# A change to a kernel

A Trainium2 kernel in raw Bass. Each change is traced through the code before it is run; then its result is given, and at the end why.

## The inputs

The reference program's inputs, by name, type and shape:

~~~text
x: float32 [12500, 32]
src: int32 [412500]
dst: int32 [412500]
edge_type_86: int32 [412500]
L0_gnn_attn_w: float32 [64]
L1_gnn_weight: float32 [16, 32, 32]
L1_gnn_w_comp: float32 [86, 16]
L1_gnn_self_loop_weight: float32 [32, 32]
L1_gnn_A1_w: float32 [32, 32]
L1_gnn_A1_b: float32 [32]
L1_gnn_A2_w: float32 [32, 32]
L1_gnn_A2_b: float32 [32]
L1_gnn_rel_emb: float32 [86, 32]
~~~

## The kernel

This version passes the check below. Parts that the changes do not touch are left out, as marked.

~~~python
from contextlib import ExitStack
import concourse.bass as bass
from concourse import mybir
fp32 = mybir.dt.float32
bf16 = mybir.dt.bfloat16
u32 = mybir.dt.uint32
ALU = mybir.AluOpType
ACT = mybir.ActivationFunctionType
AX = mybir.AxisListType
P = 128
N, D, E = 12500, 32, 412500
RELS, BASES = 86, 16
J = 98
NP = P * J
K = 62
GROUPS = 52
T = K * GROUPS
EP = P * T
EB = 512
NEB = EP // EB
SB = 14
SH = SB // 2
PAIRS = GROUPS // 2
F0 = D + 2
W0 = D + 3
RP = RELS // 2
HD = D // 2
W1 = D + 1 + HD
CN = 2 * D + RELS
JC = 2 * GROUPS
CHUNKS = 7
TB = 3
JQ = J // CHUNKS
WC = RELS * D + CN
PB = 512 // D
BIG = 1.0e38
FAR = 4.0e6
SLOPE = 0.01
EPS = 1e-5
assert E <= EP and T * (P - 1) < E and N <= NP and EP % EB == 0 and J % SB == 0
class Order:
    def __init__(self, engine, sem):
        self.engine, self.sem, self.base, self.count, self.per = engine, sem, 0, 0, None
    def done(self, ins):
        ins.then_inc(self.sem, 1)
        self.count += 1
        self.engine.wait_ge(self.sem, self.base + self.count)
    def enter(self, iteration, per):
        self.start, self.per = self.count, per
        self.base, self.count = self.start + iteration * per, 0
    def leave(self, iterations):
        assert self.count == self.per, (self.count, self.per)
        self.base, self.count = 0, self.start + iterations * self.per
def build(nc, x, src, dst, etype, attn_w, weight, w_comp, self_w, a1_w, a1_b, a2_w, a2_b, rel_emb, out):
    def dram(name, shape, dt=fp32):
        return nc.dram_tensor(name, shape, dt, kind="Internal").ap()
# ... lines 57 to 71 left out
    with ExitStack() as ctx:
        def sb(name, shape, dt=fp32):
            return ctx.enter_context(nc.sbuf_tensor(name, shape, dt))
        def sem(name):
            return ctx.enter_context(nc.semaphore(name))
        cont = sb("same_dst_as_before", [P, T])
        sdst_e = sb("dst_score_of_edge", [P, JC * D])
        curr = sdst_e[:, :].rearrange("p (j c) -> p j c", c=D)
# ... lines 80 to 95 left out
        wself = sb("self_loop_weights", [D, D])
        wattn = sb("attention_weights", [P, 2 * D])
        ident = sb("identity", [P, P])
# ... lines 99 to 111 left out
        idx = sb("edge_row_index", [P, 2, K], u32)
# ... lines 113 to 116 left out
        prev, cnt, full, thr, cbase, cedge, y0init, mnew, mcar, e1, e2, cneg = (one[:, i:i + 1] for i in range(12))
        ylast = sb("last_y_hat", [P, D])
        odd = sb("even_odd", [P, 2, 2 * K])
# ... lines 120 to 123 left out
        AW = 25800
        arena = sb("arena", [P, AW])
        def view(at, shape, dt=None):
            n = 1
            for s in shape:
# ... lines 129 to 139 left out
        place_at = [0]
        def take(shape, dt=None):
            v = view(place_at[0], shape, dt)
            n = 1
            for size in shape:
                n *= size
            place_at[0] += n
            return v
        srci, eti, dsti, dstf = (view(i * T, [T], dt) for i, dt in enumerate((u32, u32, u32, None)))
        samples = view(4 * T, [NEB])
        junk = sdst_e[:, 0:T]
        blocks = view(4 * T + NEB, [SB, EB])
        par = view(4 * T + NEB, [T, 2])
        rowi = eti
        z0 = view(0, [T])
        place_at[0] = 0
        g0 = view(4 * T + NEB + SB * EB, [2, K, F0])
        r0 = take([2, K, W0])
        b0 = take([K, D + 1])
        e0 = take([K])
        el0 = take([K])
        neg0 = take([K])
        tm0 = take([K])
        m0 = take([2, K + 1])
        d0 = take([2 * K])
        x0 = take([2 * K])
        ct = take([3 * P])
        cy = take([P])
        cn = take([P])
        cd = take([2 * P])
        cf = take([P])
        tb = view(0, [TB, RP * 2, W1])
        place_at[0] = TB * RELS * W1
        hsp = take([J + 1, P], bf16)
        hT = take([TB, P], bf16)
        xs = take([TB, D])
        xc = zeros[:, 0:JQ * D].rearrange("p (j c) -> p j c", c=D)
        sq = zeros[:, JQ * D:2 * JQ * D].rearrange("p (j c) -> p j c", c=D)
        place_at[0] = 0
        g1 = take([2, K, 2 * W1])
        z1 = take([2, K, D])
        m1 = take([K, 2, D])
        r1 = take([2, K, D])
        lg = take([K])
        th = take([K])
        av = take([K])
        aw = take([K, 2])
        pr = h[:, :, :].rearrange("p j c -> p (j c)")[:, 0:K * 2 * (HD + 1)].rearrange(
            "p (k a c) -> p k a c", a=2, c=HD + 1)
        ms = agg[:, :, :].rearrange("p j c -> p (j c)")[:, 0:K * D].rearrange("p (k c) -> p k c", c=D)
        cs = take([2, D])
        cT = take([2, P])
        ct1 = take([2 * P])
        cn1 = take([P])
        ps = ctx.enter_context(nc.psum_tensor("ps", [P, 8, 512], fp32))
        s_in = sem("s_in")
        s_x = sem("s_x")
        s_w = sem("s_w")
        s_pool_init = sem("s_pool_init")
        s_set = sem("s_set")
        s_v = sem("s_v")
        s_dstf = sem("s_dstf")
        s_dst_d = sem("s_dst_d")
        s_prev = sem("s_prev")
        s_last_d = sem("s_last_d")
# ... lines 205 to 222 left out
        s_zero1_d = sem("s_zero1_d")
        s_z0_d = sem("s_z0_d")
        s_z0 = sem("s_z0")
        s_y0init = sem("s_y0init")
        s_idx0 = [sem(f"s_idx0_{i}") for i in range(2)]
        s_g0 = [sem(f"s_g0_{i}") for i in range(2)]
        s_g0_free = sem("s_g0_free")
        s_d0 = sem("s_d0")
        s_x0 = sem("s_x0")
        s_r0 = sem("s_r0")
        s_r0_d = [sem(f"s_r0_d{i}") for i in range(2)]
        s_r0_free = sem("s_r0_free")
        s_cin = sem("s_cin")
        s_ct = sem("s_ct")
        s_cd = sem("s_cd")
        s_cx = sem("s_cx")
        s_cback = sem("s_cback")
        s_cb = sem("s_cb")
        s_crow = sem("s_crow")
# ... lines 242 to 263 left out
        s_yhat_d = sem("s_yhat_d")
        s_z1_d = sem("s_z1_d")
        s_yinit = sem("s_yinit")
        s_idx1 = [sem(f"s_idx1_{i}") for i in range(2)]
        s_g1 = [sem(f"s_g1_{i}") for i in range(2)]
        s_g1_free = sem("s_g1_free")
        s_z1 = [sem(f"s_z1_{i}") for i in range(2)]
        s_odd = [sem(f"s_odd{i}") for i in range(2)]
        s_lg = sem("s_lg")
        s_th = sem("s_th")
        s_r1 = sem("s_r1")
        s_r1_d = [sem(f"s_r1_d{i}") for i in range(2)]
        s_r1_free = sem("s_r1_free")
        s_cs = sem("s_cs")
        s_ctp = sem("s_ctp")
        s_cT = sem("s_cT")
        s_cmm = sem("s_cmm")
        s_curr = sem("s_curr")
        s_agg1 = [sem(f"s_agg1_{i}") for i in range(J // JQ)]
        s_out = sem("s_out")
        s_out_d = sem("s_out_d")
        SEG = -(-J // CHUNKS // TB) * TB
        SEGS = [SEG] * (CHUNKS - 1) + [J - SEG * (CHUNKS - 1)]
# ... lines 287 to 290 left out
        def edges(ap, lo, hi):
            return ap[lo * T:hi * T].rearrange("(p t) -> p t", t=T)
        def nodes(ap, lo, hi):
            return ap[lo * J:hi * J, :].rearrange("(p j) c -> p j c", j=J)
        def spread(ap, shape):
            return ap.unsqueeze(len(ap.shape)).to_broadcast(shape)
        block = ctx.enter_context(nc.Block())
        @block.sync
        def _(sp):
# ... lines 300 to 315 left out
            for b in range(2):
                sp.dma_start(idx[:, b, :], src_c[:, b * K:(b + 1) * K]).then_inc(s_idx0[b], 16)
            sp.wait_ge(s_feat0, 1)
            sp.dma_start(feat0_d.rearrange("(p j) c -> p j c", j=J), agg[:, :, 0:F0]).then_inc(s_feat0_d, 16)
# ... lines 320 to 325 left out
            sp.dma_start(prev[1:P, :], dst_chunks[0:P - 1, T - 1:T],
                         allow_slow_non_contiguous=True).then_inc(s_prev, 16)
            sp.dma_start(last_d.rearrange("(k c) -> k c", c=1),
                         dst_d.rearrange("(k e) c -> k (e c)", e=EB)[:, EB - 1:EB],
                         allow_slow_non_contiguous=True).then_inc(s_last_d, 16)
            sp.wait_ge(s_last_d, 16)
            sp.dma_start(samples, last_d.partition_broadcast(P)).then_inc(s_samples, 16)
# ... lines 333 to 339 left out
            sp.dma_start(a1b[:, D:D + 1], a1_b.rearrange("(a b) -> a b", b=1)).then_inc(s_w, 16)
            sp.dma_start(wself[:, :], self_w).then_inc(s_w, 16)
            for i, (w, bias) in enumerate(((a1_w, a1_b), (a2_w, a2_b))):
                at = RELS * D + i * D
# ... lines 344 to 364 left out
            sp.wait_ge(s_end_d, 32)
            sp.dma_start(start[:, :], end_d[0:NP].rearrange("(p j) -> p j", j=J)).then_inc(s_start, 16)
            row_c = row_d.rearrange("(p t) c -> p (t c)", t=T)
            sp.wait_ge(s_z0_d, 16 * J)
            sp.dma_start(z0, z0_d.rearrange("(p t) c -> p (t c)", t=T)).then_inc(s_z0, 16)
            z1_h = z1_d.rearrange("(p k t) c -> p k (t c)", p=P, t=K // 2)
            r0_c = r0_d.rearrange("(p t) c -> p t c", t=T)
            def store0(b, g, turn):
                sp.wait_ge(s_r0, g + 1)
                sp.dma_start(r0_c[:, bass.ds(g * K, K), :], r0[:, b, :, :]).then_inc(s_r0_d[b], 16)
                sp.wait_ge(s_r0_d[b], 16 * turn)
                sp.sem_inc(s_r0_free, 1)
                sp.dma_start(z1_h[:, bass.ds(g * 2, 2), :], zeros[:, :].unsqueeze(1).to_broadcast([P, 2, K * D // 2])) \
                    .then_inc(s_zero1_d, 16)
            with sp.Fori(0, PAIRS - 1) as it:
                for b in range(2):
                    store0(b, 2 * it + b, it + 1)
                    sp.dma_start(idx[:, b, :], src_c[:, bass.ds((2 * it + b + 2) * K, K)]).then_inc(s_idx0[b], 16)
            for b in range(2):
                store0(b, GROUPS - 2 + b, PAIRS)
            for b in range(2):
                sp.wait_ge(s_g0[b], 16 * K * PAIRS)
                sp.dma_start(idx[:, b, :], row_c[:, b * K:(b + 1) * K]).then_inc(s_idx1[b], 16)
            t_j = table_d.rearrange("(p j r) c -> p j (r c)", j=J, r=RP)
            def store_table(b, n):
                sp.wait_ge(s_ev_act, 6 * n + 12)
                sp.wait_ge(s_ev_dve, 4 * n + 8)
                sp.dma_start(t_j[:, bass.ds(n, 1), :].rearrange("p a c -> p (a c)"),
                             tb[:, b, :, :].rearrange("p r c -> p (r c)")).then_inc(s_tb[b], 16)
            store_table(0, 0)
# ... lines 395 to 408 left out
            def load1(b, at):
                sp.dma_start(z1[:, b, :, :], z1_c[:, bass.ds(at, K), :]).then_inc(s_z1[b], 16)
            def load_odd(b, at):
                sp.dma_start(odd[:, b, :], odd_c[:, bass.ds(at * 2, 2 * K)]).then_inc(s_odd[b], 16)
            def store1(b, g, turn):
                sp.wait_ge(s_r1, g + 1)
                sp.dma_start(r1_c[:, bass.ds(g * K, K), :], r1[:, b, :, :]).then_inc(s_r1_d[b], 16)
                sp.wait_ge(s_r1_d[b], 16 * turn)
                sp.sem_inc(s_r1_free, 1)
            for b in range(2):
                load1(b, b * K)
                load_odd(b, b * K)
            with sp.Fori(0, PAIRS - 1) as it:
                for b in range(2):
                    sp.wait_ge(s_g1[b], 16 * K * (it + 1))
                    sp.dma_start(idx[:, b, :], row_c[:, bass.ds((2 * it + b + 2) * K, K)]).then_inc(s_idx1[b], 16)
                    sp.wait_ge(s_lg, 2 * it + b + 1)
                    load1(b, (2 * it + b + 2) * K)
                    store1(b, 2 * it + b, it + 1)
                    load_odd(b, (2 * it + b + 2) * K)
            for b in range(2):
                store1(b, GROUPS - 2 + b, PAIRS)
            stores = 0
            for q in range(J // JQ):
                sp.wait_ge(s_out, q + 1)
                at = slice(q * JQ, (q + 1) * JQ)
# ... lines 435 to 443 left out
            sp.wait_ge(s_out_d, stores * 16)
            sp.wait_ge(s_zero1_d, 16 * GROUPS)
            sp.wait_ge(s_feat0_d, 16)
            sp.wait_ge(s_sdst_d, 16)
# ... lines 448 to 451 left out
        def _(pool):
            def gather(tile, table, index, done):
                pool.indirect_dma_start(tile, None, table, bass.IndirectOffsetOnAxis(ap=index, axis=0)) \
                    .then_inc(done, 16)
            pool.iota(nid_u[:, :], [[1, J]], base=0, channel_multiplier=J).then_inc(s_pool_init, 1)
            pool.iota(cbase_u[:, :], [[0, 1]], base=0, channel_multiplier=T).then_inc(s_pool_init, 1)
            pool.memset(ident[:, :], 0.0).then_inc(s_pool_init, 1)
            pool.wait_ge(s_pool_init, 3)
            pool.affine_select(out=ident[:, :], in_=ident[:, :], compare_op=ALU.not_equal, fill=1.0,
# ... lines 461 to 482 left out
            with pool.Fori(1, PAIRS) as it:
                for b in range(2):
# ... lines 485 to 487 left out
                    for k in range(K):
                        gather(g0[:, b, k, :], feat0_d, idx[:, b, k:k + 1], s_g0[b])
            def fix(rows, width, all_stored, turn):
                pool.wait_ge(all_stored, GROUPS + 2)
                gather(crow[:, 0:width], rows, cedge_u[:, 0:1], s_crow)
                pool.wait_ge(s_cfix, turn)
                pool.indirect_dma_start(rows, bass.IndirectOffsetOnAxis(ap=cedge_u[:, 0:1], axis=0),
                                        cfix[:, 0:width], None).then_inc(s_cfix_d, 16)
                pool.wait_ge(s_cfix_d, 16 * turn)
            fix(r0_d, W0, s_r0_free, 1)
            for j in range(J):
                gather(agg[:, j, :], r0_d, last[:, j:j + 1], s_agg0[j // JQ])
            pool.wait_ge(s_zero1_d, 16 * GROUPS)
            for j in range(J):
                if j == SEG * (CHUNKS - 2):
# ... lines 503 to 523 left out
        def _(act):
            act.wait_ge(s_sqrt_in, 1)
            act.activation(curr[:, 0:J, :], agg[:, :, 0:D], ACT.Square).then_inc(s_sq, 1)
            act.wait_ge(s_sqrt_in, 2)
            act.activation(rstd[:, :], small[:, :], ACT.Sqrt).then_inc(s_sqrt, 1)
            act.wait_ge(s_pool_init, 4)
            act.activation(identb[:, :], ident[:, :], ACT.Copy).then_inc(s_identb, 1)
            act.wait_ge(s_wps, 1)
            per = 5
            for q in range(0, D, per):
                n = min(per, D - q)
                act.activation(wall[0:D, 0:RELS * D].rearrange("i (r o) -> i o r", o=D)[:, q:q + n, :],
                               ps[0:D, q // per, 0:n * RELS].rearrange("i (o r) -> i o r", r=RELS),
                               ACT.Copy).then_inc(s_wrel, 1)
            act.activation(wall[:, RELS * D + 2 * D:WC], ps[0:D + 1, 7, 0:RELS], ACT.Copy).then_inc(s_wrel, 1)
            with act.Fori(0, GROUPS) as g:
                act.wait_ge(s_d0, g + 1)
                act.activation(x0, d0, ACT.Exp).then_inc(s_x0, 1)
            act.wait_ge(s_cd, 1)
            act.activation(cd[0:D + 1, :], cd[0:D + 1, :], ACT.Exp).then_inc(s_cx, 1)
            act.wait_ge(s_ce, 1)
            act.activation(one[:, 9:11], one[:, 9:11], ACT.Exp).then_inc(s_cex, 1)
            def root(c):
                at = slice(c * JQ, (c + 1) * JQ)
                act.wait_ge(s_sqrt_in, 3 + c)
                act.activation(rstd[:, at], small[:, at], ACT.Sqrt).then_inc(s_sqrt, 1)
            root(0)
            root(1)
            act.sem_inc(s_ev_act, 6)
            def take_transposed(b):
                act.activation(hT[:, b, :], ps[:, 7, 0:2 * P], ACT.Copy).then_inc(s_hT, 1)
            act.wait_ge(s_tp, 1)
            take_transposed(0)
            def slot(n, b):
                act.wait_ge(s_tp, n + 2)
                act.wait_ge(s_pnode, n + 1)
                take_transposed((b + 1) % TB)
                act.wait_ge(s_tb_free, n + 1)
                for q in (0, 2, 4):
                    act.wait_ge(s_pbank, 6 * n + q + 1)
                    act.activation(tb[:, b, q * PB:(q + 1) * PB, 0:D],
                                   ps[:, q, :].rearrange("p (r c) -> p r c", c=D),
                                   ACT.Copy).then_inc(s_ev_act, 1)
                act.wait_ge(s_pnode, n + 2)
                act.activation(xs[:, b, :], ps[:, 6, 0:D], ACT.Copy).then_inc(s_ev_act, 1)
                act.activation(tb[:, b, :, D], ps[:, 6, 2 * D:CN], ACT.Copy).then_inc(s_ev_act, 1)
                act.activation(yhat[:, bass.ds(n, 1), :].rearrange("p a c -> p (a c)"), ps[:, 6, D:2 * D],
                               ACT.Copy).then_inc(s_ev_act, 1)
            for c in range(CHUNKS):
                if 1 <= c < CHUNKS - 1:
                    root(c + 1)
                if c == CHUNKS - 2:
                    act.wait_ge(s_h1, CHUNKS)
                    act.dma_start(h1_d.rearrange("(p j) c -> p j c", j=J), h[:, :, :]).then_inc(s_h1_d, 16)
                with act.Fori(0, SEGS[c] // TB) as it:
                    for u in range(TB):
                        slot(SEG * c + TB * it + u, u)
                for u in range(SEGS[c] % TB):
                    slot(SEG * c + SEGS[c] // TB * TB + u, u)
            act.wait_ge(s_hl, 16 * J)
            with act.Fori(0, GROUPS) as g:
                act.wait_ge(s_lg, g + 1)
                act.activation(th, lg, ACT.Tanh, scale=float(D) ** -0.5).then_inc(s_th, 1)
                for i in range(2):
                    act.activation(cs[:, i, :], curr[:, bass.ds(2 * g + i, 1), :].rearrange("p a c -> p (a c)"),
                                   ACT.Copy).then_inc(s_cs, 1)
                act.wait_ge(s_ctp, g + 1)
                act.activation(cT[0:D, :, :].rearrange("c i p -> c (i p)"), ps[0:D, 4, 0:2 * P],
                               ACT.Copy).then_inc(s_cT, 1)
                act.wait_ge(s_cmm, g + 1)
                act.nop(nofuse=True)
                act.activation(curr[:, bass.ds(2 * g, 2), :].rearrange("p a c -> p (a c)"), ps[:, 5, 0:2 * D],
                               ACT.Copy).then_inc(s_curr, 1)
        @block.tensor
        def _(pe):
            pe.wait_ge(s_w, 160)
            bas = basis.rearrange("b (i o) -> b i o", o=D)
            for q in range(D):
                nc.tensor.matmul(ps[0:D, q // 5, q % 5 * RELS:(q % 5 + 1) * RELS], bas[:, :, q], comp_t[:, :],
                                 start=True, stop=True)
            nc.tensor.matmul(ps[0:D + 1, 7, 0:RELS], a1b[:, :], rel_t[:, :], start=True, stop=True) \
                .then_inc(s_wps, 1)
            pe.wait_ge(s_pool_init, 4)
            pe.wait_ge(s_wrel, 8)
            pe.wait_ge(s_cin, 1)
            for i in range(3):
                ins = nc.tensor.transpose(ps[0:D + 1, 0, i * P:(i + 1) * P], cin[:, i, :], ident[:, :])
            ins.then_inc(s_ct, 1)
            pe.wait_ge(s_cback, 1)
            nc.tensor.transpose(ps[:, 1, 0:D + 1], cn[0:D + 1, :], ident[0:D + 1, 0:D + 1])
            nc.tensor.transpose(ps[:, 1, D + 1:2 * D + 2], cy[0:D + 1, :], ident[0:D + 1, 0:D + 1]) \
                .then_inc(s_cb, 1)
            pe.wait_ge(s_h1, 1)
            pe.wait_ge(s_identb, 1)
            pe.wait_ge(s_wplaced, 9 * 16)
            def transpose_slot(n):
                parts = hsp[:, bass.ds(n, 1), :].rearrange("p a c -> p (a c)")
                for i in range(2):
                    ins = nc.tensor.matmul(ps[:, 7, i * P:(i + 1) * P], parts[:, i * P:(i + 1) * P], identb[:, :],
                                           start=True, stop=True)
                ins.then_inc(s_tp, 1)
            transpose_slot(0)
            pe.nop(nofuse=True).then_inc(s_pnode, 1)
            def slot(n, b):
                pe.wait_ge(s_hT, n + 1)
                pe.nop(nofuse=True)
                transpose_slot(n + 1)
                for q in range(6):
                    if q % 2 == 0:
                        pe.wait_ge(s_ev_act, 6 * n + q // 2 + 1)
                    else:
                        pe.wait_ge(s_ev_dve, 4 * n + q // 2 + 1)
                    cols = min(PB, RELS - q * PB) * D
                    at = slice(q * 512, q * 512 + cols)
                    nc.tensor.matmul(ps[:, q, 0:cols], hT[:, b, 0:P], wa[:, at], start=True, stop=False)
                    nc.tensor.matmul(ps[:, q, 0:cols], hT[:, b, P:2 * P], wb[:, at], start=False, stop=True) \
                        .then_inc(s_pbank, 1)
                pe.wait_ge(s_ev_act, 6 * n + 6)
                at = slice(RELS * D, WC)
                nc.tensor.matmul(ps[:, 6, 0:CN], hT[:, b, 0:P], wa[:, at], start=True, stop=False)
                nc.tensor.matmul(ps[:, 6, 0:CN], hT[:, b, P:2 * P], wb[:, at], start=False, stop=False)
                nc.tensor.matmul(ps[:, 6, 0:CN], ones3[:, :], wbias[:, :], start=False, stop=True) \
                    .then_inc(s_pnode, 1)
            for c in range(CHUNKS):
                pe.wait_ge(s_h1, min(c + 2, CHUNKS))
                with pe.Fori(0, SEGS[c] // TB) as it:
                    for u in range(TB):
                        slot(SEG * c + TB * it + u, u)
                for u in range(SEGS[c] % TB):
                    slot(SEG * c + SEGS[c] // TB * TB + u, u)
            with pe.Fori(0, GROUPS) as g:
                pe.wait_ge(s_cs, 2 * g + 2)
                for i in range(2):
                    ins = nc.tensor.transpose(ps[0:D, 4, i * P:(i + 1) * P], cs[:, i, :], ident[:, :])
                ins.then_inc(s_ctp, 1)
                pe.wait_ge(s_cT, g + 1)
                for i in range(2):
                    ins = nc.tensor.matmul(ps[:, 5, i * D:(i + 1) * D], cT[0:D, i, :], wself[:, :],
                                           start=True, stop=True)
                ins.then_inc(s_cmm, 1)
            pe.wait_ge(s_cin, 2)
            for i in range(2):
                ins = nc.tensor.transpose(ps[0:D, 0, i * P:(i + 1) * P], cin[:, i, 0:D], ident[:, :])
            ins.then_inc(s_ct, 1)
            pe.wait_ge(s_cback, 2)
            nc.tensor.transpose(ps[:, 1, 0:D], cn1[0:D, :], ident[0:D, 0:D]).then_inc(s_cb, 1)
        @block.vector
        def _(v):
            order = Order(v, s_v)
            done = order.done
            pad = e_rest
            v.memset(xt[:, :, :], 0.0)
# ... lines 676 to 686 left out
            roots = [0]
            def layer_norm(at, count, xc, sq, to, square=None):
                sm, wide = small[:, at], [P, count, D]
                done(v.tensor_reduce(sm, xt[:, at, :], AX.X, ALU.add))
# ... lines 691 to 694 left out
                else:
                    v.tensor_tensor(xc, xt[:, at, :], spread(sm, wide), ALU.add).then_inc(s_sqrt_in, 1)
                    v.wait_ge(square, 1)
                done(v.tensor_reduce(sm, sq, AX.X, ALU.add))
# ... lines 699 to 707 left out
            def weighted(half):
                w = wattn[:, half * D:(half + 1) * D].unsqueeze(1).to_broadcast([P, J, D])
                done(v.tensor_tensor(sq0, h0, w, ALU.mult))
# ... lines 711 to 749 left out
            for q in range(J // SH):
                v.wait_ge(s_blk[q % 2], 16 * SH * (q // 2 + 1))
                for i in range(SH):
                    j = q * SH + i
                    ins = v.tensor_scalar(junk[:, 0:EB], blocks[:, j % SB, :], nid[:, j:j + 1], None, ALU.is_le,
                                          ALU.add, accum_out=ccnt[:, j:j + 1])
                    if i < SH - 1:
                        done(ins)
                ins.then_inc(s_blk_used, 1)
                v.wait_ge(s_blk_used, q + 1)
            v.scalar_tensor_tensor(out=end[:, :], in0=kcnt[:, :], scalar=float(EB), in1=ccnt[:, :], op0=ALU.mult,
                                   op1=ALU.add).then_inc(s_end, 1)
            v.wait_ge(s_start, 16)
            done(v.tensor_tensor(nonempty[:, :], start[:, :], end[:, :], ALU.is_lt))
            done(v.tensor_scalar(kcnt[:, :], nonempty[:, :], -FAR, FAR, ALU.mult, ALU.add))
            v.tensor_tensor(scat[:, :], start[:, :], kcnt[:, :], ALU.add)
            v.tensor_scalar(last[:, :], end[:, :], -1.0, 0.0, ALU.add, ALU.max).then_inc(s_nodeidx, 1)
            v.wait_ge(s_z0, 16)
            v.wait_ge(s_y0init, 16)
            v.wait_ge(s_nodeidx, 1)
            done(v.tensor_tensor_scan(sdst_e[:, 0:T], cont[:, :], z0, y0init, ALU.mult, ALU.add))
            v.memset(m0[:, 1, K:K + 1], -BIG).then_inc(s_g0_free, 2)
            v.memset(r0[:, 1, K - 1:K, :], 0.0).then_inc(s_r0_free, 2)
            v.wait_ge(s_r0_free, 2)
            with v.Fori(0, PAIRS) as it:
                order.enter(it, 10)
                for b in range(2):
                    g = 2 * it + b
                    at = bass.ds(g * K, K)
                    v.wait_ge(s_g0[b], 16 * K * (it + 1))
                    v.tensor_scalar(neg0, cont[:, at], BIG, -BIG, ALU.mult, ALU.add)
                    done(v.tensor_tensor(e0, g0[:, b, :, D + 1], sdst_e[:, at], ALU.add))
                    done(v.scalar_tensor_tensor(out=el0, in0=e0, scalar=SLOPE, in1=e0, op0=ALU.mult, op1=ALU.max))
                    v.tensor_copy(m0[:, b, 0:1], m0[:, 1 - b, K:K + 1])
                    done(v.tensor_tensor_scan(m0[:, b, 1:K + 1], neg0, el0, m0[:, 1 - b, K:K + 1], ALU.add, ALU.max))
                    v.tensor_tensor(d0[:, K:2 * K], el0, m0[:, b, 1:K + 1], ALU.subtract)
                    done(v.tensor_tensor(tm0, m0[:, b, 0:K], neg0, ALU.add))
                    v.tensor_tensor(d0[:, 0:K], tm0, m0[:, b, 1:K + 1], ALU.subtract).then_inc(s_d0, 1)
                    v.wait_ge(s_x0, g + 1)
                    v.tensor_tensor(b0, g0[:, b, :, 0:D + 1], spread(x0[:, K:2 * K], [P, K, D + 1]), ALU.mult) \
                        .then_inc(s_g0_free, 1)
                    v.wait_ge(s_g0_free, g + 3)
                    v.wait_ge(s_r0_free, g + 1)
                    v.tensor_copy(r0[:, b, :, D + 2], idx[:, b, :])
                    done(v.tensor_copy(r0[:, b, :, D + 1], m0[:, b, 1:K + 1]))
                    for c in range(D + 1):
                        ins = v.tensor_tensor_scan(r0[:, b, :, c], x0[:, 0:K], b0[:, :, c],
                                                   r0[:, 1 - b, K - 1, c:c + 1], ALU.mult, ALU.add)
                    ins.then_inc(s_r0, 1)
                    v.wait_ge(s_r0, g + 1)
                order.leave(PAIRS)
            F, C = D + 1, P - 1
            tail = r0[:, 1, K - 1, :]
            v.tensor_copy(cin[:, 0, :], tail[:, 0:F])
            v.tensor_copy(cin[:, 1, :], tail[:, F:F + 1].to_broadcast([P, F]))
            v.tensor_scalar(cin[:, 2, :], thr.to_broadcast([P, F]), BIG, -BIG, ALU.mult, ALU.add).then_inc(s_cin, 1)
            v.tensor_scalar(cneg, cont[:, 0:1], BIG, -BIG, ALU.mult, ALU.add)
            v.memset(cd[0:F, :], 0.0)
            v.memset(cy[0:F, 0:1], -BIG)
            v.memset(cn[0:F, 0:1], 0.0)
            v.wait_ge(s_ct, 1)
            done(v.tensor_copy(ct[0:F, :], ps[0:F, 0, 0:3 * P]))
            sums, maxs, negs = (ct[0:F, i * P:i * P + C] for i in range(3))
            done(v.tensor_tensor_scan(cy[0:F, 1:P], negs, maxs, -BIG, ALU.add, ALU.max))
            done(v.tensor_tensor(cf[0:F, 0:C], cy[0:F, 0:C], negs, ALU.add))
            v.tensor_tensor(cd[0:F, 0:C], cf[0:F, 0:C], cy[0:F, 1:P], ALU.subtract)
# ... lines 816 to 834 left out
            v.memset(hsp[:, J, :], 0.0)
            v.wait_ge(s_zero1_d, 16 * GROUPS)
            def finish(q):
                at, wide = slice(q * JQ, (q + 1) * JQ), [P, JQ, D]
# ... lines 839 to 846 left out
                def place(first, count, part):
                    return v.tensor_copy(blocks8[:, :, first:first + count, :],
                                         part.unsqueeze(2).to_broadcast([P, JQ, count, D]))
# ... lines 850 to 859 left out
            def slot(n, b):
                v.wait_ge(s_tb_free, n + 1)
                for q in (1, 3, 5):
                    rels = min(PB, RELS - q * PB)
                    v.wait_ge(s_pbank, 6 * n + q + 1)
                    v.tensor_copy(tb[:, b, q * PB:q * PB + rels, 0:D],
                                  ps[:, q, 0:rels * D].rearrange("p (r c) -> p r c", c=D)).then_inc(s_ev_dve, 1)
                v.wait_ge(s_ev_act, 6 * n + 10)
                v.tensor_copy(tb[:, b, :, D + 1:W1].rearrange("p (r a) c -> p r a c", a=2),
                              xs[:, b, :].rearrange("p (a c) -> p a c", a=2).unsqueeze(1)
                              .to_broadcast([P, RP, 2, HD])).then_inc(s_ev_dve, 1)
            for c in range(CHUNKS):
                if 1 <= c < CHUNKS - 1:
                    finish(c + 1)
                with v.Fori(0, SEGS[c] // TB) as it:
                    for u in range(TB):
                        slot(SEG * c + TB * it + u, u)
                for u in range(SEGS[c] % TB):
                    slot(SEG * c + SEGS[c] // TB * TB + u, u)
            v.wait_ge(s_yinit, 16)
            v.memset(av, 0.0).then_inc(s_g1_free, 2)
            v.memset(r1[:, 1, K - 1:K, :], 0.0).then_inc(s_r1_free, 2)
            v.wait_ge(s_r1_free, 2)
            v.wait_ge(s_g1_free, 2)
            with v.Fori(0, PAIRS) as it:
                order.enter(it, 10)
                for b in range(2):
                    g = 2 * it + b
                    at = bass.ds(g * K, K)
                    v.wait_ge(s_z1[b], 16 * (it + 1))
                    for c in range(D):
                        ins = v.tensor_tensor_scan(z1[:, b, :, c], cont[:, at], z1[:, b, :, c], ylast[:, c:c + 1],
                                                   ALU.mult, ALU.add)
                    done(ins)
                    v.tensor_copy(ylast[:, :], z1[:, b, K - 1, :])
                    v.wait_ge(s_g1[b], 16 * K * (it + 1))
                    v.wait_ge(s_odd[b], 16 * (it + 1))
                    rows = g1[:, b, :, :].rearrange("p k (a c) -> p k a c", a=2)
                    which = odd[:, b, :].rearrange("p (k a) -> p k a", a=2)
                    v.tensor_tensor(pr[:, :, :, HD], rows[:, :, :, D], which, ALU.mult)
                    done(v.tensor_tensor(pr[:, :, :, 0:HD], rows[:, :, :, D + 1:W1],
                                         z1[:, b, :, :].rearrange("p k (a c) -> p k a c", a=2), ALU.mult))
                    v.tensor_reduce(lg, pr.rearrange("p k a c -> p k (a c)"), AX.X, ALU.add).then_inc(s_lg, 1)
                    v.wait_ge(s_th, g + 1)
                    done(v.tensor_scalar(av, th, 0.0, None, ALU.max))
                    done(v.tensor_tensor(aw, which, spread(av, [P, K, 2]), ALU.mult))
                    v.tensor_tensor(m1, rows[:, :, :, 0:D], spread(aw, [P, K, 2, D]), ALU.mult) \
                        .then_inc(s_g1_free, 1)
                    v.wait_ge(s_g1_free, g + 3)
                    done(v.tensor_tensor(ms, m1[:, :, 0, :], m1[:, :, 1, :], ALU.add))
                    v.wait_ge(s_r1_free, g + 1)
                    for c in range(D):
                        ins = v.tensor_tensor_scan(r1[:, b, :, c], cont[:, at], ms[:, :, c],
                                                   r1[:, 1 - b, K - 1, c:c + 1], ALU.mult, ALU.add)
                    ins.then_inc(s_r1, 1)
                    v.wait_ge(s_r1, g + 1)
                order.leave(PAIRS)
            v.tensor_copy(cin[:, 0, 0:D], r1[:, 1, K - 1, :])
            v.tensor_copy(cin[:, 1, 0:D], thr.to_broadcast([P, D])).then_inc(s_cin, 1)
            v.memset(cn1[0:D, 0:1], 0.0)
            v.wait_ge(s_ct, 2)
            done(v.tensor_copy(ct1[0:D, :], ps[0:D, 0, 0:2 * P]))
            v.tensor_tensor_scan(cn1[0:D, 1:P], ct1[0:D, P:P + C], ct1[0:D, 0:C], 0.0, ALU.mult, ALU.add) \
                .then_inc(s_cback, 1)
            v.wait_ge(s_cb, 2)
            done(v.tensor_copy(cnb[:, 0, 0:D], ps[:, 1, 0:D]))
            v.wait_ge(s_crow, 32)
            v.scalar_tensor_tensor(out=cfix[:, 0:D], in0=cnb[:, 0, 0:D], scalar=cont[:, 0:1], in1=crow[:, 0:D],
                                   op0=ALU.mult, op1=ALU.add).then_inc(s_cfix, 1)
            v.wait_ge(s_curr, GROUPS)
            for q in range(J // JQ):
                at = slice(q * JQ, (q + 1) * JQ)
# ... lines 932 to 934 left out
                v.scalar_tensor_tensor(out=xt[:, at, :], in0=yhat[:, at, :], scalar=0.0, in1=xt[:, at, :],
                                       op0=ALU.max, op1=ALU.add).then_inc(s_out, 1)
INPUTS = ["x", "src", "dst", "edge_type_86", "L0_gnn_attn_w", "L1_gnn_weight", "L1_gnn_w_comp",
          "L1_gnn_self_loop_weight", "L1_gnn_A1_w", "L1_gnn_A1_b", "L1_gnn_A2_w", "L1_gnn_A2_b", "L1_gnn_rel_emb"]
def kernel(**inputs):
# ... lines 940 to 944 left out
    for name in INPUTS:
        a = np.ascontiguousarray(inputs[name])
        arrays[f"in_{name}"] = a
        args.append(nc.dram_tensor(f"in_{name}", a.shape, mybir.dt.from_np(a.dtype), kind="ExternalInput").ap())
    args.append(nc.dram_tensor("out_0", (N, D), fp32, kind="ExternalOutput").ap())
# ... lines 950 to 953 left out
~~~

## The check

Each version is built for the chip and then run in the instruction-level simulator with its race detector on. The run must end, and the outputs must be finite and agree with the reference within bounds. A version can fail by a data race, a semaphore race, a deadlock, NaN or inf, wrong values, a read of memory that it has not written, or a refusal by the build. The simulator fills memory that was never written with NaN and refuses most reads of bytes that still belong to an earlier tile.

## Change 1, to the kernel above

~~~diff
--- before.py
+++ after.py
@@ -160,9 +160,7 @@
         el0 = take([K])
         neg0 = take([K])
         tm0 = take([K])
-        m0 = take([2, K + 1])
         d0 = take([2 * K])
-        x0 = take([2 * K])
         ct = take([3 * P])
         cy = take([P])
         cn = take([P])
@@ -178,12 +176,10 @@
         place_at[0] = 0
         g1 = take([2, K, 2 * W1])
         z1 = take([2, K, D])
-        m1 = take([K, 2, D])
+        m1e = take([K, D])
         r1 = take([2, K, D])
         lg = take([K])
-        th = take([K])
         av = take([K])
-        aw = take([K, 2])
         pr = h[:, :, :].rearrange("p j c -> p (j c)")[:, 0:K * 2 * (HD + 1)].rearrange(
             "p (k a c) -> p k a c", a=2, c=HD + 1)
         ms = agg[:, :, :].rearrange("p j c -> p (j c)")[:, 0:K * D].rearrange("p (k c) -> p k c", c=D)
@@ -192,6 +188,16 @@
         ct1 = take([2 * P])
         cn1 = take([P])
         ps = ctx.enter_context(nc.psum_tensor("ps", [P, 8, 512], fp32))
+        sdp = [ps[:, 0, i * K:(i + 1) * K] for i in range(2)]
+        x0 = ps[:, 0, 2 * K:4 * K]
+        neg0p, slope0 = (ps[:, 0, i * K:(i + 1) * K] for i in range(4, 6))
+        m0 = ps[:, 0, 6 * K:8 * K + 2].rearrange("p (a k) -> p a k", a=2)
+        z1p = ps[:, 0:4, :].rearrange("p b (k c) -> p (b k) c", c=D)[:, 0:K, :]
+        m1o = z1p
+        contp = [ps[:, 4, i * K:(i + 1) * K] for i in range(2)]
+        oddp = [ps[:, 4, (2 + 2 * i) * K:(4 + 2 * i) * K] for i in range(2)]
+        aw = ps[:, 4, 6 * K:8 * K].rearrange("p (k a) -> p k a", a=2)
+        th = ps[:, 5, 256:256 + K]
         s_in = sem("s_in")
         s_x = sem("s_x")
         s_w = sem("s_w")
@@ -229,6 +235,9 @@
         s_g0_free = sem("s_g0_free")
         s_d0 = sem("s_d0")
         s_x0 = sem("s_x0")
+        s_sde = sem("s_sde")
+        s_sdp = sem("s_sdp")
+        s_rx = sem("s_rx")
         s_r0 = sem("s_r0")
         s_r0_d = [sem(f"s_r0_d{i}") for i in range(2)]
         s_r0_free = sem("s_r0_free")
@@ -270,6 +279,8 @@
         s_z1 = [sem(f"s_z1_{i}") for i in range(2)]
         s_odd = [sem(f"s_odd{i}") for i in range(2)]
         s_lg = sem("s_lg")
+        s_contp = sem("s_contp")
+        s_z1_used = sem("s_z1_used")
         s_th = sem("s_th")
         s_r1 = sem("s_r1")
         s_r1_d = [sem(f"s_r1_d{i}") for i in range(2)]
@@ -371,6 +382,7 @@
             r0_c = r0_d.rearrange("(p t) c -> p t c", t=T)
             def store0(b, g, turn):
                 sp.wait_ge(s_r0, g + 1)
+                sp.wait_ge(s_rx, g + 1)
                 sp.dma_start(r0_c[:, bass.ds(g * K, K), :], r0[:, b, :, :]).then_inc(s_r0_d[b], 16)
                 sp.wait_ge(s_r0_d[b], 16 * turn)
                 sp.sem_inc(s_r0_free, 1)
@@ -422,7 +434,7 @@
                 for b in range(2):
                     sp.wait_ge(s_g1[b], 16 * K * (it + 1))
                     sp.dma_start(idx[:, b, :], row_c[:, bass.ds((2 * it + b + 2) * K, K)]).then_inc(s_idx1[b], 16)
-                    sp.wait_ge(s_lg, 2 * it + b + 1)
+                    sp.wait_ge(s_z1_used, 2 * it + b + 1)
                     load1(b, (2 * it + b + 2) * K)
                     store1(b, 2 * it + b, it + 1)
                     load_odd(b, (2 * it + b + 2) * K)
@@ -536,9 +548,21 @@
                                ps[0:D, q // per, 0:n * RELS].rearrange("i (o r) -> i o r", r=RELS),
                                ACT.Copy).then_inc(s_wrel, 1)
             act.activation(wall[:, RELS * D + 2 * D:WC], ps[0:D + 1, 7, 0:RELS], ACT.Copy).then_inc(s_wrel, 1)
-            with act.Fori(0, GROUPS) as g:
+            act.wait_ge(s_sde, 1)
+            act.activation(sdp[0], sdst_e[:, 0:K], ACT.Copy).then_inc(s_sdp, 1)
+            def soft0(g, b, more):
                 act.wait_ge(s_d0, g + 1)
                 act.activation(x0, d0, ACT.Exp).then_inc(s_x0, 1)
+                if more:
+                    act.activation(sdp[1 - b], sdst_e[:, bass.ds((g + 1) * K, K)], ACT.Copy).then_inc(s_sdp, 1)
+                act.wait_ge(s_r0_free, g + 1)
+                act.activation(r0[:, b, :, D + 2], idx[:, b, :], ACT.Copy)
+                act.activation(r0[:, b, :, D + 1], m0[:, b, 1:K + 1], ACT.Copy).then_inc(s_rx, 1)
+            with act.Fori(0, PAIRS - 1) as it:
+                for b in range(2):
+                    soft0(2 * it + b, b, True)
+            soft0(GROUPS - 2, 0, True)
+            soft0(GROUPS - 1, 1, False)
             act.wait_ge(s_cd, 1)
             act.activation(cd[0:D + 1, :], cd[0:D + 1, :], ACT.Exp).then_inc(s_cx, 1)
             act.wait_ge(s_ce, 1)
@@ -581,19 +605,31 @@
                 for u in range(SEGS[c] % TB):
                     slot(SEG * c + SEGS[c] // TB * TB + u, u)
             act.wait_ge(s_hl, 16 * J)
-            with act.Fori(0, GROUPS) as g:
+            def masks(b, g, turn):
+                act.wait_ge(s_odd[b], 16 * turn)
+                act.activation(contp[b], cont[:, bass.ds(g * K, K)], ACT.Copy)
+                act.activation(oddp[b], odd[:, b, :], ACT.Copy).then_inc(s_contp, 1)
+            def edges1(g, b, turn):
                 act.wait_ge(s_lg, g + 1)
                 act.activation(th, lg, ACT.Tanh, scale=float(D) ** -0.5).then_inc(s_th, 1)
+                if turn is not None:
+                    masks(1 - b, g + 1, turn)
                 for i in range(2):
                     act.activation(cs[:, i, :], curr[:, bass.ds(2 * g + i, 1), :].rearrange("p a c -> p (a c)"),
                                    ACT.Copy).then_inc(s_cs, 1)
                 act.wait_ge(s_ctp, g + 1)
-                act.activation(cT[0:D, :, :].rearrange("c i p -> c (i p)"), ps[0:D, 4, 0:2 * P],
+                act.activation(cT[0:D, :, :].rearrange("c i p -> c (i p)"), ps[0:D, 5, 0:2 * P],
                                ACT.Copy).then_inc(s_cT, 1)
                 act.wait_ge(s_cmm, g + 1)
                 act.nop(nofuse=True)
-                act.activation(curr[:, bass.ds(2 * g, 2), :].rearrange("p a c -> p (a c)"), ps[:, 5, 0:2 * D],
+                act.activation(curr[:, bass.ds(2 * g, 2), :].rearrange("p a c -> p (a c)"), ps[:, 6, 0:2 * D],
                                ACT.Copy).then_inc(s_curr, 1)
+            masks(0, 0, 1)
+            with act.Fori(0, PAIRS - 1) as it:
+                edges1(2 * it, 0, it + 1)
+                edges1(2 * it + 1, 1, it + 2)
+            edges1(GROUPS - 2, 0, PAIRS)
+            edges1(GROUPS - 1, 1, None)
         @block.tensor
         def _(pe):
             pe.wait_ge(s_w, 160)
@@ -654,11 +690,11 @@
             with pe.Fori(0, GROUPS) as g:
                 pe.wait_ge(s_cs, 2 * g + 2)
                 for i in range(2):
-                    ins = nc.tensor.transpose(ps[0:D, 4, i * P:(i + 1) * P], cs[:, i, :], ident[:, :])
+                    ins = nc.tensor.transpose(ps[0:D, 5, i * P:(i + 1) * P], cs[:, i, :], ident[:, :])
                 ins.then_inc(s_ctp, 1)
                 pe.wait_ge(s_cT, g + 1)
                 for i in range(2):
-                    ins = nc.tensor.matmul(ps[:, 5, i * D:(i + 1) * D], cT[0:D, i, :], wself[:, :],
+                    ins = nc.tensor.matmul(ps[:, 6, i * D:(i + 1) * D], cT[0:D, i, :], wself[:, :],
                                            start=True, stop=True)
                 ins.then_inc(s_cmm, 1)
             pe.wait_ge(s_cin, 2)
@@ -767,21 +803,25 @@
             v.wait_ge(s_z0, 16)
             v.wait_ge(s_y0init, 16)
             v.wait_ge(s_nodeidx, 1)
-            done(v.tensor_tensor_scan(sdst_e[:, 0:T], cont[:, :], z0, y0init, ALU.mult, ALU.add))
+            v.tensor_tensor_scan(sdst_e[:, 0:T], cont[:, :], z0, y0init, ALU.mult, ALU.add).then_inc(s_sde, 1)
+            v.wait_ge(s_sde, 1)
             v.memset(m0[:, 1, K:K + 1], -BIG).then_inc(s_g0_free, 2)
             v.memset(r0[:, 1, K - 1:K, :], 0.0).then_inc(s_r0_free, 2)
             v.wait_ge(s_r0_free, 2)
             with v.Fori(0, PAIRS) as it:
-                order.enter(it, 10)
+                order.enter(it, 12)
                 for b in range(2):
                     g = 2 * it + b
                     at = bass.ds(g * K, K)
+                    done(v.tensor_scalar(neg0p, cont[:, at], BIG, -BIG, ALU.mult, ALU.add))
+                    v.tensor_copy(neg0, neg0p)
+                    v.wait_ge(s_sdp, g + 1)
                     v.wait_ge(s_g0[b], 16 * K * (it + 1))
-                    v.tensor_scalar(neg0, cont[:, at], BIG, -BIG, ALU.mult, ALU.add)
-                    done(v.tensor_tensor(e0, g0[:, b, :, D + 1], sdst_e[:, at], ALU.add))
-                    done(v.scalar_tensor_tensor(out=el0, in0=e0, scalar=SLOPE, in1=e0, op0=ALU.mult, op1=ALU.max))
+                    done(v.tensor_tensor(e0, g0[:, b, :, D + 1], sdp[b], ALU.add))
+                    done(v.tensor_scalar(slope0, e0, SLOPE, None, ALU.mult))
+                    done(v.tensor_tensor(el0, slope0, e0, ALU.max))
                     v.tensor_copy(m0[:, b, 0:1], m0[:, 1 - b, K:K + 1])
-                    done(v.tensor_tensor_scan(m0[:, b, 1:K + 1], neg0, el0, m0[:, 1 - b, K:K + 1], ALU.add, ALU.max))
+                    done(v.tensor_tensor_scan(m0[:, b, 1:K + 1], neg0p, el0, m0[:, 1 - b, K:K + 1], ALU.add, ALU.max))
                     v.tensor_tensor(d0[:, K:2 * K], el0, m0[:, b, 1:K + 1], ALU.subtract)
                     done(v.tensor_tensor(tm0, m0[:, b, 0:K], neg0, ALU.add))
                     v.tensor_tensor(d0[:, 0:K], tm0, m0[:, b, 1:K + 1], ALU.subtract).then_inc(s_d0, 1)
@@ -790,13 +830,12 @@
                         .then_inc(s_g0_free, 1)
                     v.wait_ge(s_g0_free, g + 3)
                     v.wait_ge(s_r0_free, g + 1)
-                    v.tensor_copy(r0[:, b, :, D + 2], idx[:, b, :])
-                    done(v.tensor_copy(r0[:, b, :, D + 1], m0[:, b, 1:K + 1]))
                     for c in range(D + 1):
                         ins = v.tensor_tensor_scan(r0[:, b, :, c], x0[:, 0:K], b0[:, :, c],
                                                    r0[:, 1 - b, K - 1, c:c + 1], ALU.mult, ALU.add)
                     ins.then_inc(s_r0, 1)
                     v.wait_ge(s_r0, g + 1)
+                    v.wait_ge(s_rx, g + 1)
                 order.leave(PAIRS)
             F, C = D + 1, P - 1
             tail = r0[:, 1, K - 1, :]
@@ -882,34 +921,35 @@
             v.wait_ge(s_r1_free, 2)
             v.wait_ge(s_g1_free, 2)
             with v.Fori(0, PAIRS) as it:
-                order.enter(it, 10)
+                order.enter(it, 8)
                 for b in range(2):
                     g = 2 * it + b
-                    at = bass.ds(g * K, K)
+                    v.wait_ge(s_contp, g + 1)
                     v.wait_ge(s_z1[b], 16 * (it + 1))
                     for c in range(D):
-                        ins = v.tensor_tensor_scan(z1[:, b, :, c], cont[:, at], z1[:, b, :, c], ylast[:, c:c + 1],
+                        ins = v.tensor_tensor_scan(z1p[:, :, c], contp[b], z1[:, b, :, c], ylast[:, c:c + 1],
                                                    ALU.mult, ALU.add)
-                    done(ins)
-                    v.tensor_copy(ylast[:, :], z1[:, b, K - 1, :])
+                    ins.then_inc(s_z1_used, 1)
+                    v.wait_ge(s_z1_used, g + 1)
+                    v.tensor_copy(ylast[:, :], z1p[:, K - 1, :])
                     v.wait_ge(s_g1[b], 16 * K * (it + 1))
-                    v.wait_ge(s_odd[b], 16 * (it + 1))
                     rows = g1[:, b, :, :].rearrange("p k (a c) -> p k a c", a=2)
-                    which = odd[:, b, :].rearrange("p (k a) -> p k a", a=2)
+                    which = oddp[b].rearrange("p (k a) -> p k a", a=2)
                     v.tensor_tensor(pr[:, :, :, HD], rows[:, :, :, D], which, ALU.mult)
                     done(v.tensor_tensor(pr[:, :, :, 0:HD], rows[:, :, :, D + 1:W1],
-                                         z1[:, b, :, :].rearrange("p k (a c) -> p k a c", a=2), ALU.mult))
+                                         z1p.rearrange("p k (a c) -> p k a c", a=2), ALU.mult))
                     v.tensor_reduce(lg, pr.rearrange("p k a c -> p k (a c)"), AX.X, ALU.add).then_inc(s_lg, 1)
                     v.wait_ge(s_th, g + 1)
                     done(v.tensor_scalar(av, th, 0.0, None, ALU.max))
                     done(v.tensor_tensor(aw, which, spread(av, [P, K, 2]), ALU.mult))
-                    v.tensor_tensor(m1, rows[:, :, :, 0:D], spread(aw, [P, K, 2, D]), ALU.mult) \
+                    v.tensor_tensor(m1o, rows[:, :, 1, 0:D], spread(aw[:, :, 1], [P, K, D]), ALU.mult)
+                    v.tensor_tensor(m1e, rows[:, :, 0, 0:D], spread(aw[:, :, 0], [P, K, D]), ALU.mult) \
                         .then_inc(s_g1_free, 1)
                     v.wait_ge(s_g1_free, g + 3)
-                    done(v.tensor_tensor(ms, m1[:, :, 0, :], m1[:, :, 1, :], ALU.add))
+                    done(v.tensor_tensor(ms, m1e, m1o, ALU.add))
                     v.wait_ge(s_r1_free, g + 1)
                     for c in range(D):
-                        ins = v.tensor_tensor_scan(r1[:, b, :, c], cont[:, at], ms[:, :, c],
+                        ins = v.tensor_tensor_scan(r1[:, b, :, c], contp[b], ms[:, :, c],
                                                    r1[:, 1 - b, K - 1, c:c + 1], ALU.mult, ALU.add)
                     ins.then_inc(s_r1, 1)
                     v.wait_ge(s_r1, g + 1)
~~~

### Trace

1. Hunks in order.
- Arena: `m0`, `x0`, `m1`, `th`, `aw` leave SBUF; `m1e` [K, D] is added. The arena use shrinks.
- PSUM views, layer 0, bank 0: `sdp` cols 0:124, `x0` 124:248, `neg0p` 248:310, `slope0` 310:372, `m0` 372:498.
- PSUM views, layer 1: `z1p` = `m1o` banks 0 to 3 (62·32 = 1984 of 2048 words); bank 4 holds `contp` 0:124, `oddp` 124:372, `aw` 372:496; `th` is bank 5, 256:318.
- New semaphores: `s_sde`, `s_sdp`, `s_rx`, `s_contp`, `s_z1_used`.
- SP: `store0` waits `s_rx`; `load1` waits `s_z1_used` in place of `s_lg`.
- ACT layer 0: `soft0` copies `sdp`, and writes `r0` columns D+1, D+2.
- ACT layer 1: `masks` writes `contp`/`oddp`; banks 4→5 and 5→6.
- PE: banks 4→5 and 5→6.
- DVE layer 0: `order.enter(it, 12)`, PSUM operands, new waits.
- DVE layer 1: `order.enter(it, 8)`, scans into `z1p`, `m1` split in two.

2. Order counts. Layer 0 per b: `neg0p`, `e0`, `slope0`, `el0`, scan, `tm0` = 6, so 12 per trip. Layer 1 per b: `pr`, `av`, `aw`, `ms` = 4, so 8. The assert in `leave` holds for both.

3. Operand legality. The Trainium skill page "PSUM — Partial Sum Buffer" allows a VectorE instruction one PSUM tensor input, pointer scalars not counted, and 4-byte writes.
- `e0`: `sdp` only. `el0`: `slope0` only.
- The max scan: `neg0p`, plus the [P,1] initial value from `m0`. The Trainium skill does not say whether a scan's initial value counts as a pointer scalar; this stays a small build risk.
- `tm0`: `m0` with the SBUF `neg0`. `b0`: `x0` only.
- `aw`: `which` with the SBUF `av`. `ms`: `m1o` only.
All views are fp32. No instruction has two PSUM tensor streams. The u32 `idx` copy on ACT passes through fp32; node ids below 12544 are exact.

4. The same page states the collision rule: two engines on one bank × quadrant at once collide, on disjoint columns too, and reads against reads too. Every view above spans all 128 partitions, so each ACT/DVE pair on one bank needs a semaphore order.

5. Bank 0 before the loop. ACT writes `sdp[0]` after `act.wait_ge(s_sde, 1)`. DVE passes `v.wait_ge(s_sde, 1)` at the same count and runs `v.memset(m0[:, 1, K:K + 1], -BIG)`, a write to bank 0, column 497. It then waits `s_r0_free` ≥ 2, which its own memset supplies, and writes `neg0p` (bank 0) and reads it in `v.tensor_copy(neg0, neg0p)`. Does DVE wait for the ACT copy first? `v.wait_ge(s_sdp, g + 1)` comes only after these three instructions. Does ACT wait for DVE? Its last wait before the copy is `s_sde`, raised by the scan that precedes them. Both streams are released by one increment and touch bank 0 with nothing between them: an unordered pair on one bank, disjoint columns.

6. Bank 0 inside the loop, g = 0, b = 0. ACT waits `s_d0` ≥ 1, writes `x0`, increments `s_x0`. DVE waits `s_x0` ≥ 1 and reads `x0[:, K:2 * K]` for `b0`, then `x0[:, 0:K]` in 33 scans. ACT meanwhile goes straight on to write `sdp[1]`, waits `s_r0_free` ≥ 1 (already 2), and reads `m0[:, 0, 1:K + 1]`. DVE waits for these only at `v.wait_ge(s_rx, g + 1)`, after the scans. So the ACT write of `sdp[1 - b]` and read of `m0` run beside DVE reads of `x0` in bank 0. The `b0` multiply covers 62·33 elements per partition, and the ACT copies follow the exp at once, so the overlap is in time as well. The same holds at g = 25; at g = 51 `more` is False but the `m0` read remains.

7. Byte-level order in layer 0, leaving banks aside.
- `sdp[1 - b]` for g+1 is written after `s_d0` ≥ g+1; its last reader, `e0` of g−1, finished under `done`. The count is one at the start plus 51 = 52, and DVE's last wait is 52.
- `x0` of g+1 waits `s_d0` ≥ g+2, raised after DVE's `s_r0` wait for g.
- `m0[:, b]` is rewritten at g+2, after the `s_rx` wait of g.
- `idx[:, b]` is reloaded by SP after `store0`, which now waits `s_rx`.
- `r0` columns 33 and 34 wait `s_r0_free` ≥ g+1, the store of g−2.
- `sdp[0]` against PE's first bank-0 matmuls: ACT passed `s_wps` ≥ 1 earlier. DVE's bank-0 memset against ACT's `wall` copies from bank 0 has no printed wait; part of the DVE code before it is left out.
- `tensor_copy(neg0, neg0p)` is covered by the `done` of `e0`.
The addresses are ordered; only the bank is shared.

8. Layer 1, bank 4, g = 0. ACT writes `th`, increments `s_th`, then `masks(1, 1, 1)` writes `contp[1]` and `oddp[1]` in bank 4. DVE, released by `s_th` ≥ 1, computes `av`, then reads `oddp[0]` and writes `aw`, bank 4. Its wait `s_contp` ≥ 2 comes only at g = 1. This is a second unordered pair on one bank.

9. Layer 1, bank 5. DVE reads `th` after `s_th` ≥ g+1. PE writes `ps[0:D, 5, ...]` after `s_cs` ≥ 2g+2, raised by ACT after the tanh. Nothing ties PE to DVE's `av`; partitions 0 to 31 are shared, so a PE write and a DVE read in quadrant 0 are unordered.

10. Remaining places. `load_odd(b)` follows `store1`, which waits `s_r1` ≥ g+1; that lies after DVE's `s_contp` wait, so ACT's read of `odd` is done. `masks` turns: g+1 = 1 waits `s_odd[1]` ≥ 16, g+1 = 2 waits `s_odd[0]` ≥ 32, the last waits 16·26; SP supplies 26 loads each. ACT waiting on `s_odd[1 - b]` needs `s_r1` ≥ g, already met at `s_lg` ≥ g+1, so no cycle forms. `m1o` overwrites `z1p` after the `done` of `pr`, which also follows the `ylast` copy. `s_z1_used` reaches g+1 after the scans that are now the only readers of `z1`.

11. Weighing. Counts and asserts agree, no wait cycle appears, and each new view has a writer before its first read. The scan's initial value in PSUM is an open but small chance of a build refusal. The bank-0 sharing of steps 5 and 6 lacks an order on every schedule and is met first, at the start of the layer-0 loop; steps 8 and 9 come later. The forecast is a PSUM bank conflict between ACT and DVE on bank 0, reported as a data race.

Verdict before the run: it fails with a data race (chance of passing: 10 in 100).

### Result

The version failed with a data race.

~~~text
PsumBankConflict: PSUM bank conflict (core 0): DVE WRITE(ps) and the earlier Activation WRITE(ps) both use PSUM bank 0, partitions 0-31, and nothing orders them: the earlier instruction is Activation instruction #12 and engine DVE is only synchronized with Activation instructions through #11.
Prior Instruction I-3509 : ACT Activation wait:S[s_sde]>=1 out=[dt.float32@ps_set:[[4096, 128], [1, 62]]] in=[dt.float32@dst_score_of_edge_set:[[3328, 128], [1, 62]], 0, 1, 0] func=ActivationFunctionType.Copy  update:S[s_sdp]++1
Current Instruction I-6408 : DVE Memset out=[dt.float32@ps_set+497:[[4096, 128], [1, 1]]] mode=Const constant=4271273625  update:S[s_g0_free]+=2
~~~

## Trying a fix

Step 5 found this: Activation #12 (I-3509) writes `sdp[0]`, DVE's Memset (I-6408) writes `m0` at column 497, both in bank 0; DVE is synchronized only through #11. Steps 6, 8 and 9 name the like sharing in banks 0, 4 and 5. Separate banks keep the overlap.

~~~diff
--- before.py
+++ after.py
@@ -189,13 +189,13 @@
         cn1 = take([P])
         ps = ctx.enter_context(nc.psum_tensor("ps", [P, 8, 512], fp32))
-        sdp = [ps[:, 0, i * K:(i + 1) * K] for i in range(2)]
-        x0 = ps[:, 0, 2 * K:4 * K]
+        sdp = [ps[:, 1 + i, 0:K] for i in range(2)]
+        x0 = ps[:, 3, 0:2 * K]
         neg0p, slope0 = (ps[:, 0, i * K:(i + 1) * K] for i in range(4, 6))
         m0 = ps[:, 0, 6 * K:8 * K + 2].rearrange("p (a k) -> p a k", a=2)
         z1p = ps[:, 0:4, :].rearrange("p b (k c) -> p (b k) c", c=D)[:, 0:K, :]
         m1o = z1p
-        contp = [ps[:, 4, i * K:(i + 1) * K] for i in range(2)]
-        oddp = [ps[:, 4, (2 + 2 * i) * K:(4 + 2 * i) * K] for i in range(2)]
-        aw = ps[:, 4, 6 * K:8 * K].rearrange("p (k a) -> p k a", a=2)
+        contp = [ps[:, 4 + 3 * i, 0:K] for i in range(2)]
+        oddp = [ps[:, 4 + 3 * i, K:3 * K] for i in range(2)]
+        aw = ps[:, 5, 0:2 * K].rearrange("p (k a) -> p k a", a=2)
         th = ps[:, 5, 256:256 + K]
         s_in = sem("s_in")
@@ -619,5 +619,5 @@
                                    ACT.Copy).then_inc(s_cs, 1)
                 act.wait_ge(s_ctp, g + 1)
-                act.activation(cT[0:D, :, :].rearrange("c i p -> c (i p)"), ps[0:D, 5, 0:2 * P],
+                act.activation(cT[0:D, :, :].rearrange("c i p -> c (i p)"), ps[0:D, 6, 2 * P:4 * P],
                                ACT.Copy).then_inc(s_cT, 1)
                 act.wait_ge(s_cmm, g + 1)
@@ -691,5 +691,5 @@
                 pe.wait_ge(s_cs, 2 * g + 2)
                 for i in range(2):
-                    ins = nc.tensor.transpose(ps[0:D, 5, i * P:(i + 1) * P], cs[:, i, :], ident[:, :])
+                    ins = nc.tensor.transpose(ps[0:D, 6, (2 + i) * P:(3 + i) * P], cs[:, i, :], ident[:, :])
                 ins.then_inc(s_ctp, 1)
                 pe.wait_ge(s_cT, g + 1)
~~~

Bank 0 keeps `m0`, `neg0p` and `slope0`, ordered by `s_d0` and `s_rx`; the `sdp` halves and `x0` get banks 1 to 3. Layer 1 gives each mask parity its own bank, `th` and `aw` bank 5, and PE bank 6, where `s_cs`, `s_ctp`, `s_cT` and `s_cmm` alternate PE and ACT. No semaphore count changes. Left-out uses of these banks and a later hidden fault remain risks; a pass is likely. Chance of passing: 84 in 100.

The patched version passed the check.

The pass confirms the separate banks as a whole; no run tested the moves in banks 4 to 7 alone, and the patched version was not run on a chip. The patch cures the fault: the two writes that the message names are now in banks 1 and 0, no wait is added, and ACT's copies may still overlap DVE's work. Nothing of the change is given up but its packing into fewer banks.

## Why change 1 failed

The deciding rule, which step 4 takes from the Trainium skill page "PSUM — Partial Sum Buffer", is that two engines on one bank × quadrant at once collide even on disjoint columns. That page says the chip raises `PSUM_COLLISION` and mostly drops a colliding write, so a chip meets this fault when the two overlap. Before the change `m0` lay in SBUF, so its memset did not touch PSUM, and DVE added `sdst_e` from SBUF, so ACT's copy into `sdp` did not exist.

The trace in hindsight. Step 5 decided it, naming the exact pair before the run. The patched version keeps the scan with `neg0p` and an initial value from `m0` in PSUM, so step 3's build doubt is settled for the build; the run settles nothing about the chip. Step 3 was wrong to leave the point open: the [P, 1] initial value is the scan's pointer scalar, which the rule it quotes does not count. The conflicts of steps 6, 8 and 9 were not run alone; the patched version has none of them. Step 7's doubt about the memset against the `wall` copies rested on left-out lines; the message shows DVE synchronized with ACT up to the instruction just before the `sdp[0]` copy, which takes in those copies.

To carry over. When a change moves buffers into PSUM views, list for each bank every engine that touches it, and check that semaphores order each pair by bank × quadrant, not by column. Include one-off memsets before a loop that share a releasing semaphore with another engine.
